# A change to a kernel

A Trainium2 kernel in raw Bass. Each change is traced through the code before it is run; then its result is given, and at the end why.

## The inputs

The reference program's inputs, by name, type and shape:

~~~text
x: float32 [8, 112, 256]
ctx_512: float32 [8, 375, 128]
mask_BxSxS_ik0: int32 [8, 112, 112]
mask_Bx1xS2_if1: int32 [8, 1, 375]
L0_xattn_Wq: float32 [256, 256]
L0_xattn_bq: float32 [256]
L0_xattn_Wk: float32 [128, 256]
L0_xattn_bk: float32 [256]
L0_xattn_Wv: float32 [128, 256]
L0_xattn_bv: float32 [256]
L0_xattn_Wo: float32 [256, 256]
L0_xattn_bo: float32 [256]
L1_xattn_Wq: float32 [256, 256]
L1_xattn_bq: float32 [256]
L1_xattn_Wk: float32 [128, 256]
L1_xattn_bk: float32 [256]
L1_xattn_Wv: float32 [128, 256]
L1_xattn_bv: float32 [256]
L1_xattn_gamma: float32 [256]
L1_xattn_beta: float32 [256]
L2_xattn_Wq: float32 [256, 256]
L2_xattn_bq: float32 [256]
L2_xattn_Wk: float32 [128, 256]
L2_xattn_bk: float32 [256]
L2_xattn_Wv: float32 [128, 256]
L2_xattn_bv: float32 [256]
L2_xattn_Wo: float32 [256, 256]
L2_xattn_bo: float32 [256]
L3_xattn_norm_g: float32 [256]
L3_xattn_norm_b: float32 [256]
L3_xattn_sa_kv: float32 [6, 256, 2048]
L3_xattn_sa_q: float32 [6, 256, 1024]
L3_xattn_sa_ow: float32 [6, 1024, 256]
L3_xattn_sa_ob: float32 [6, 256]
L3_xattn_ca_kv: float32 [6, 128, 2048]
L3_xattn_ca_q: float32 [6, 256, 1024]
L3_xattn_ca_ow: float32 [6, 1024, 256]
L3_xattn_ca_ob: float32 [6, 256]
L3_xattn_ff_w1: float32 [6, 256, 1024]
L3_xattn_ff_b1: float32 [6, 1024]
L3_xattn_ff_w2: float32 [6, 1024, 256]
L3_xattn_ff_b2: float32 [6, 256]
L3_xattn_pre_g: float32 [6, 256]
L3_xattn_pre_b: float32 [6, 256]
~~~

## The kernel

This version passes the check below. Parts that the changes do not touch are left out, as marked.

~~~python
import concourse.bass as bass
from concourse import mybir
from contextlib import ExitStack
def attention_layers(nc, x, ctx_nat, ctx_tr, self_mask, ctx_mask, front, dec, out):
    f32, f32r, i32 = mybir.dt.float32, mybir.dt.float32r, mybir.dt.int32
    ALU, ACT, AX = mybir.AluOpType, mybir.ActivationFunctionType, mybir.AxisListType
    ds = bass.ds
    B, S, E = x.shape
    _, S2, C = ctx_nat.shape
    L, _, HDIM = dec["sa_q"].shape
    P = 128
    EK = E // P
# ... lines 13 to 15 left out
    FC = dec["ff_w1"].shape[2] // P
    NB = 2
    PAIRS = B // NB
    T2 = NB * S
    KJ = 3
    KR = S2 // KJ
    G = 4
    GB = H // G
    SG = NB * GB
# ... lines 25 to 27 left out
    FRONT_SCALE = float(E) ** -0.5
    SCALE = float(D) ** -0.5
    MASKED = -1.0e9 / SCALE
    NU = PAIRS
    assert B == NU * NB and NU % 2 == 0
    FRONT_TR = ("proj0", "sum0")
# ... lines 34 to 42 stand in the diff
    QC = {"proj0": V2, "proj1": 1 + V2, "tr0": 0, "tr1": 0}
    QC_SETS = (("proj0", "proj1"), ("tr0", "tr1"))
    QC_FILLS = HALF // 2
    Q_END = 1 + V2 + QC_FILLS + HC
# ... lines 47 to 49 left out
    PROBS = 6
    ROWS = H * S
    TB = ROWS // P
    NT = NB * TB
    HALVES = 4
    HT = NT // HALVES
# ... lines 56 to 82 left out
    FRONT_LOOP, START, MAIN_LOOP = range(3)
    class Place:
        def __init__(self, part, it=0):
            self.part, self.it, self.n = part, it, {}
            self.self_0 = NT if part == 2 else 0
            self.tr_0 = QC_FILLS + HALVES if part == 2 else 0
        def base(self, name):
            if self.part == FRONT_LOOP:
                return 0
            if self.part == START:
                return FRONT[name]
            return FRONT[name] + BETWEEN.get(name, 0) + self.it * MAIN[name]
        def at(self, name, k):
            return self.base(name) + k
        def emptied(self, name, k):
            return self.base(name) + k + 1
        def next(self, name):
            self.n[name] = self.n.get(name, 0) + 1
            return self.n[name] - 1
        def check(self):
            want = (FRONT, BETWEEN, MAIN)[self.part]
            for name, n in self.n.items():
                assert n == want[name], (name, n, want[name])
    def rounds_in(it):
# ... lines 107 to 109 left out
        first = LAYER_ROUNDS * (l + 1) + ITERATION_ROUNDS * p
# ... lines 111 to 114 left out
    with scope:
        def sb(name, shape, dt=f32):
            return scope.enter_context(nc.sbuf_tensor(name, shape, dt))
        def in_one_place(name, name_r, shape, dt=f32, dt_r=f32r):
            with nc.sbuf_tensor(name, shape, dt) as first:
                pass
            return first, sb(name_r, shape, dt_r)
        def sem(name):
            return scope.enter_context(nc.semaphore(name))
        ident = sb("ident", [P, P])
# ... lines 125 to 127 left out
        ctxT = sb("ctxT", [P, B * S2])
# ... lines 129 to 140 left out
        norm = sb("norm", [P, 2, EK])
# ... lines 142 to 144 left out
        stats = sb("stats", [S, NB, 6])
        mv2 = sb("mv", [S, NU, NB, 2])
        mv = mv2[:, 0]
        veps = sb("veps", [S, NU, NB])
        rstd2 = sb("rstd", [S, NU, NB])
# ... lines 150 to 161 left out
        tn, tn_next = (q_flat[0:S, n:n + NB * E].rearrange("p (b e) -> p b e", b=NB) for n in (0, FC * T2))
# ... lines 163 to 165 left out
        prob = sb("prob", [P, PROBS, G * S])
# ... lines 167 to 172 left out
        negmax = sb("negmax", [P, G * SG + NT])
        total = sb("total", [P, G * SG + NT])
        rtotal = sb("rtotal", [P, G * SG + NT])
        smask = sb("smask", [S, NB, S], i32)
        sbias = sb("sbias", [S, NB, S])
        cmask, cbias = in_one_place("cmask", "cbias", [P, NB, S2], i32, f32)
        def heads(a, first):
            return a.rearrange("p b (h s) -> p h b s", h=H)[:, first:first + G - 1:2]
        def context_rows(m, g):
            b, first = m // (HALVES // NB), m % (HALVES // NB) * HT * P
            return cT[:, b, first:first + HT * P].rearrange("p (t q) -> p t q", q=P)[:, :, g * R:(g + 1) * R]
        FW = 2 * EK * E + 2 * E
        fw = [q_flat[:, 0:FW], q_flat[:, FW:2 * FW], oT[:, :, :].rearrange("p c t -> p (c t)")[:, 0:FW]]
        fwq = [a[:, 0:EK * E].rearrange("p (k n) -> p k n", k=EK) for a in fw]
        fwo = [a[:, EK * E:2 * EK * E].rearrange("p (k n) -> p k n", k=EK) for a in fw]
        fwk = [a[:, 2 * EK * E:2 * EK * E + E] for a in fw]
        fwv = [a[:, 2 * EK * E + E:FW] for a in fw]
        f1_flat, f2_flat, co_flat, cq_flat, wo_flat, kT_flat = (
            a[:, :, :].rearrange("p k n -> p (k n)") for a in (f_1, f_2, c_o, c_q, w_o, kT))
        low_0, low_1 = before_low[:, 0, :], before_low[:, 1, :]
        pT_rest = pT[:, 1, :, :].rearrange("p t k -> p (t k)")
        prob_flat = prob[:, :, :].rearrange("p i k -> p (i k)")
        k_end, q_end = NB * EK * S2, NB * EK * S2 + EK * T2
        def by_chunk(a):
            return a.rearrange("p (k n) -> p k n", k=EK)
# ... lines 198 to 204 stand in the diff
        ftnT = [tnT] + [by_chunk(f1_flat[:, u * EK * T2:(u + 1) * EK * T2]) for u in range(1, NU)]
        faT = [tnT_next] + [by_chunk(kT_flat[:, u * EK * T2:(u + 1) * EK * T2]) for u in range(NU - 1)]
        fcT = [kT_flat[:, 6 * T2:7 * T2], kT_flat[:, 7 * T2:8 * T2], f1_flat[:, 8 * T2:9 * T2], low_1[:, NB * E:NB * E + T2]]
        ftw = [tw, by_batch(f2_flat[0:S, k_end:k_end + NB * E]), by_batch(low_0[0:S, 5 * E:7 * E]), by_batch(low_1[0:S, 0:NB * E])]
        fctxN = [ctx4[0:KR, :, :, :].rearrange("p b j c -> p (b j c)")[:, u * NB * KJ * C:(u + 1) * NB * KJ * C]
                 .rearrange("p (b j c) -> p b j c", b=NB, j=KJ) for u in range(NU)]
        fcmask = [a[:, u % 2 * NB * S2:(u % 2 + 1) * NB * S2].bitcast(i32).rearrange("p (b s) -> p b s", b=NB)
# ... lines 212 to 217 stand in the diff
        ready = {n: sem(f"{n}_ready") for n in banks}
        taken = {n: sem(f"{n}_taken") for n in banks if "score" not in n}
# ... lines 220 to 225 stand in the diff
        ctx_masked = sem("ctx_masked")
        ctx_loaded = sem("ctx_loaded")
        smask_loaded = sem("smask_loaded")
        cmask_loaded = sem("cmask_loaded")
        smask_used = sem("smask_used")
        cbias_written = sem("cbias_written")
# ... lines 232 to 234 left out
        pool_step = sem("pool_step")
# ... lines 236 to 238 left out
        tn_ready = sem("tn_ready")
# ... lines 240 to 246 left out
        turned = sem("turned")
        pool_passed = sem("pool_passed")
        split_ready = sem("split_ready")
        high_ready = sem("high_ready")
        tn_full_ready = sem("tn_full_ready")
        tn_high_ready = sem("tn_high_ready")
        tn_low_ready = sem("tn_low_ready")
        stage_step = sem("stage_step")
        parts_ready = sem("parts_ready")
# ... lines 256 to 264 stand in the diff
            def load_pair_x(u):
                sp.dma_start(ftw[u][:, :, :], x[ds(u * NB, NB)].rearrange("b s e -> s b e")).then_inc(x_loaded, 16)
            def load_pair_fmask(u):
                sp.dma_start(fcmask[u], ctx_mask[ds(u * NB, NB)].partition_broadcast(P)).then_inc(fmask_loaded, 16)
# ... lines 269 to 311 left out
            def load_small(l):
# ... lines 313 to 316 left out
                sp.dma_start(o_bias[:, 2, :], dec["ff_b2"][ds(l, 1)].partition_broadcast(S)).then_inc(loaded["small"], 16)
            def load_out_bias(n, name, l):
                sp.dma_start(o_bias[:, n, :], dec[name][ds(l, 1)].partition_broadcast(S)).then_inc(loaded[name], 16)
            def load_rows(indices, rows):
                for n, a in zip(indices, rows):
                    sp.dma_start(fbias[:, n, :], a.partition_broadcast(KR)).then_inc(rows_loaded, 16)
# ... lines 323 to 335 stand in the diff
                if n == 0:
                    for u in range(NU):
                        load_pair_ctx(u)
                    load_rows(range(5), (front[0]["bo"], front[2]["bo"], front[1]["bv_row"], front[1]["gamma"],
# ... lines 340 to 345 stand in the diff
            load_first(w_vq[:, 1, :, :], "sa_q", "first_w_q")
            load_first(w_vq[:, 0, :, :], "sa_v", "first_w_v")
            load_raw(0)
            load_ca(0)
            load_out_bias(0, "sa_ob", 0)
            load_out_bias(1, "ca_ob", 0)
            load_small(0)
            for r in range(LAYER_ROUNDS):
                store_parts(r)
                if r < LAYER_ROUNDS - 1:
# ... lines 356 to 362 stand in the diff
            load_pair_ctx4(0)
            sp.wait_ge(ready["proj1"], Place(START).at("proj1", HC))
            load_raw(LAYER_ROUNDS)
            for it in range(L * PAIRS):
                at = Place(MAIN_LOOP, it)
# ... lines 368 to 394 left out
                if new_layer:
                    load_ca(l + 1)
                    load_c_q_o(l + 1)
                    sp.wait_ge(taken["proj1"], at.emptied("proj1", FF_OUT + 1))
                    load_small(l + 1)
            sp.wait_ge(taken["proj1"], Place(MAIN_LOOP, L * PAIRS).emptied("proj1", 0))
            sp.dma_start(out.rearrange("b s e -> s b e"), t_all[:, :, :]).then_inc(stored, 16)
            sp.wait_ge(stored, 16)
# ... lines 403 to 419 stand in the diff
                k = at.next("stats")
                pool.wait_ge(stats_ready, at.at("stats", k + 1))
                pool.tensor_tensor(veps[:, u], mv2[:, u, :, 1], eps[:, which, :], ALU.add).then_inc(pool_step, 1)
                pool.wait_ge(pool_step, at.at("pool", at.next("pool") + 1))
                pool.tensor_tensor(rstd2[:, u], veps[:, u], minus_half[:, :], ALU.pow).then_inc(rstd_ready, 1)
            def add_bias(bias, tw=tw):
# ... lines 426 to 431 stand in the diff
                pool.wait_ge(stage_step, r + 1)
                pool.tensor_tensor(stage_parts[:, 1, :], stage[:, 1, :], stage_parts[:, 0, :].bitcast(f32), ALU.subtract)\
                    .then_inc(parts_ready, 1)
            def load_parts(it, which, name):
                l = min(it // PAIRS, L - 1)
# ... lines 437 to 443 stand in the diff
                add_bias(fbias[0:S, 0, :], ftw[u])
            for r in range(LAYER_ROUNDS):
                parts_of_weights(r)
# ... lines 447 to 455 stand in the diff
                pool.wait_ge(mv_ready, at.at("norm", k + 1))
                b = slice(k % NB, k % NB + 1)
                pool.tensor_tensor(veps[:, 0, b], mv2[:, 0, b, 1], eps[:, 0, b], ALU.add).then_inc(pool_step, 1)
                pool.wait_ge(pool_step, at.at("pool", at.next("pool") + 1))
                pool.tensor_tensor(rstd2[:, 0, b], veps[:, 0, b], minus_half[:, b], ALU.pow).then_inc(deviation_ready, 1)
# ... lines 461 to 526 left out
        def _(pe):
            def fill(at, name):
                if name in taken:
                    pe.wait_ge(taken[name], at.emptied(name, at.next(name)))
                return banks[name]
            def done(ins, name):
                ins.then_inc(ready[name], 1)
            def transposes_of(at, a, name="proj0"):
                bank = fill(at, name)
                for k in range(EK):
                    for b in range(NB):
                        ins = pe.transpose(bank[:, k * T2 + b * S:k * T2 + (b + 1) * S], a[:, b, k * P:(k + 1) * P],
                                           ident[0:S, 0:S])
                done(ins, name)
            def project(at, name, weights, moving):
                bank = fill(at, name)
                for k, (w, m) in enumerate(zip(weights, moving)):
                    ins = pe.matmul(bank[0:w.shape[1], 0:m.shape[1]], w, m, start=k == 0, stop=k == len(weights) - 1)
                done(ins, name)
            def out_rows(at, stationary, weights, written=0, slots=("proj1",), between=None):
                counts = dict(at.n)
                for b in range(NB):
                    if between and b == 1:
                        between()
                    if b < len(slots):
                        bank, col = fill(at, slots[b]), 0
                    else:
                        col = b * E
                    terms = [(a[:, b * S:(b + 1) * S], w) for a, w in zip(stationary, weights)]
                    for k, (a, w) in enumerate(terms):
                        if written and b == 0:
                            name, fills = f"proj{k // written % 2}", len(terms) // 2 // written
                            pe.wait_ge(taken[name], at.emptied(name, counts[name] - fills + k // written // 2 + 1))
# ... lines 560 to 594 stand in the diff
                            if (k - NB) // (NU * NB) == 1:
# ... lines 596 to 620 stand in the diff
                            name = f"tr{b}"
                            pe.wait_ge(prob_ready, at.at("prob", (n * NU + u) * NB + b + 1))
                            bank = fill(at, name)
                            for j in range(KJ):
                                ins = pe.transpose(bank[0:KR, j * S:(j + 1) * S],
                                                   fprob[NB * u + b][0:S, j * KR:(j + 1) * KR], ident[0:S, 0:S])
# ... lines 627 to 631 left out
                for u in range(NU):
                    for b in range(NB):
                        if n != 1:
                            pe.wait_ge(taken[f"tr{b}"], at.emptied(f"tr{b}", before.get(f"tr{b}", 0) + u + 1))
                        else:
                            pe.wait_ge(prob_ready, at.at("prob", (n * NU + u) * NB + b + 1))
                        project(at, f"sum{b}", [fctxN[u][:, b, j, :] for j in range(KJ)],
                                [probT[:, b, j, u * S:(u + 1) * S] for j in range(KJ)])
                for u in range(NU):
# ... lines 641 to 663 stand in the diff
                    pe.wait_ge(tn_ready, at.at("tn", NB * n + b + 1))
                    for k in range(EK):
                        ins = pe.transpose(bank[:, k * T2 + b * S:k * T2 + (b + 1) * S], a[:, b, k * P:(k + 1) * P],
                                           ident[0:S, 0:S])
                done(ins, name)
# ... lines 669 to 677 left out
            def emptied(at, *names):
                for name in names:
                    pe.wait_ge(taken[name], at.emptied(name, at.n[name]))
# ... lines 681 to 687 left out
            OUT_SLOTS = ("sum1", "proj1")
# ... lines 689 to 748 left out
            for l in range(L):
                for p in range(PAIRS):
# ... lines 751 to 848 left out
                    out_rows(at, [oT[:, c, :] for c in range(HC)], [c_o[:, c, :] for c in range(HC)], written=2,
                             slots=OUT_SLOTS)
# ... lines 851 to 871 left out
                    out_rows(at, [hT[:, c, :] for c in range(FC)], [f_2[:, c, :] for c in range(FC)], written=1,
                             slots=OUT_SLOTS, between=between)
# ... lines 874 to 876 left out
        def _(act):
            def filled(at, name):
                act.wait_ge(ready[name], at.at(name, at.next(name) + 1))
                return banks[name]
            def copy(o, i):
                return act.activation(o, i, ACT.Copy)
            def plus(o, i, bias):
                return act.activation(o, i, ACT.Identity, bias=bias)
            def softmax_row(at, k, o, i, scale, col):
                act.wait_ge(negmax_ready, at.at("negmax", k + 1))
                rows = o.shape[0]
                act.activation(o, i, ACT.Exp, bias=negmax[0:rows, col:col + 1], scale=scale,
                               accum_out=total[0:rows, col:col + 1]).then_inc(exp_ready, 1)
            act.wait_ge(setup_done, 1)
            at = Place(FRONT_LOOP)
            for n in range(3):
# ... lines 893 to 902 stand in the diff
                        if n != 1:
                            softmax_row(at, k, fprob[m][0:S, 0:S2], fprob[m][0:S, 0:S2], -1.0, m)
                        else:
                            bank = banks[f"score{b}"]
                            act.wait_ge(negmax_ready, at.at("negmax", k + 1))
                            for j in range(KJ):
                                col = NU * NB + KJ * m + j
                                ins = act.activation(fprob[m][0:KR, j * S:(j + 1) * S], bank[0:KR, j * S:(j + 1) * S],
# ... lines 911 to 929 stand in the diff
                        copy(probT[:, 0, :, u * S:(u + 1) * S], bank[0:KR, 0:KJ * S].rearrange("p (j s) -> p j s", j=KJ))\
                            .then_inc(taken["tr0"], 1)
                for u in range(NU):
                    bank = filled(at, "sum0")
# ... lines 934 to 941 stand in the diff
                    ins = act.activation(o[:, k, :], bank[:, k * T2:(k + 1) * T2], ACT.Identity,
                                         scale=scale_bias[:, 0, k:k + 1], bias=scale_bias[:, 1, k:k + 1])
                    if to_parts:
# ... lines 945 to 1067 left out
        def _(dve):
            def filled(at, name):
                dve.wait_ge(ready[name], at.at(name, at.next(name) + 1))
                return banks[name]
# ... lines 1072 to 1074 left out
            def link(at, ins):
                ins.then_inc(dve_step, 1)
                linked(at)
            def linked(at):
                gate(dve_step, at.at("dve", at.next("dve") + 1))
            def plus(o, i, bias):
                return dve.tensor_scalar(o, i, bias, None, ALU.add)
# ... lines 1082 to 1092 left out
            def normalise(o, a, b, u=0):
                return dve.tensor_scalar(o, a[:, b, :], mv2[:, u, b, 0:1], rstd2[:, u, b:b + 1], ALU.subtract, ALU.mult)
# ... lines 1095 to 1109 left out
            first = t_all[:, 0:NB, :]
            dve.wait_ge(setup_done, 1)
            at = Place(FRONT_LOOP)
            dve.wait_ge(x_loaded, 16 * NU)
            for n in range(3):
# ... lines 1115 to 1124 stand in the diff
                    for b in range(NB):
                        m = NB * u + b
# ... lines 1127 to 1133 stand in the diff
                            bank = filled(at, f"score{b}")
                            link(at, dve.reduce_max(rtotal[0:KR, columns_of(m)],
                                                    bank[0:KR, 0:KJ * S].rearrange("p (j s) -> p j s", j=KJ), AX.X))
                            dve.tensor_scalar(negmax[0:KR, columns_of(m)], rtotal[0:KR, columns_of(m)], -FRONT_SCALE,
                                              None, ALU.mult).then_inc(negmax_ready, 1)
# ... lines 1139 to 1150 stand in the diff
                        m = NB * u + b
                        dve.wait_ge(exp_ready, at.at("exp", (n * NU + u) * NB + b + 1))
                        if n != 1:
                            link(at, dve.reciprocal(rtotal[0:S, m:m + 1], total[0:S, m:m + 1]))
                            dve.tensor_scalar(fprob[m][0:S, 0:S2], fprob[m][0:S, 0:S2], rtotal[0:S, m:m + 1], None,
                                              ALU.mult).then_inc(prob_ready, 1)
                        else:
                            link(at, dve.reciprocal(rtotal[0:KR, columns_of(m)], total[0:KR, columns_of(m)]))
                            dve.tensor_tensor(probT[:, b, :, u * S:(u + 1) * S],
# ... lines 1160 to 1177 stand in the diff
                        dve.tensor_copy(probT[:, 1, :, u * S:(u + 1) * S],
                                        bank[0:KR, 0:KJ * S].rearrange("p (j s) -> p j s", j=KJ)).then_inc(taken["tr1"], 1)
                for u in range(NU):
                    bank = filled(at, "sum1")
                    dve.tensor_copy(fcT[u][:, S:T2], bank[:, 0:S]).then_inc(taken["sum1"], 1)
                    if n == 2:
                        if u == 0:
                            dve.wait_ge(fmask_loaded, 16 * NU)
                        pair_ctx = ctxT[:, u * NB * S2:(u + 1) * NB * S2]
                        dve.scalar_tensor_tensor(pair_ctx, fcmask[u].rearrange("p b s -> p (b s)"), 0.0, pair_ctx,
# ... lines 1188 to 1215 stand in the diff
                    dve.wait_ge(tn_full_ready, EK * (done - 1) + k + 1)
                    ins = dve.tensor_copy(high[:, k, :], full[:, k, :])
                ins.then_inc(tn_high_ready, 1)
                gate(tn_high_ready, done)
                dve.tensor_tensor(low[:, :, :], full[:, :, :], high[:, :, :].bitcast(f32), ALU.subtract).then_inc(tn_low_ready, 1)
            def chunk(at, o, n):
                bank = filled(at, "proj1")
                dve.tensor_copy(o, bank[0:o.shape[0], 0:n]).then_inc(taken["proj1"], 1)
# ... lines 1224 to 1238 left out
            def self_maxima(at, g):
# ... lines 1240 to 1244 left out
                for h in range(G):
                    col = G * g + h
                    ins = dve.tensor_tensor_reduce(out=prob[0:S, k % PROBS, h * S:(h + 1) * S],
                                                   in0=banks[name][0:S, h * S:(h + 1) * S], in1=sbias[:, g // GB, :],
                                                   scale=-SCALE, scalar=3.4e38, op0=ALU.add, op1=ALU.min,
# ... lines 1250 to 1253 left out
                dve.tensor_copy(probT[0:S, 1, g // 2 % 2, :], bank[0:S, 0:G * S]).then_inc(taken["tr1"], 1)
# ... lines 1255 to 1333 left out
                            dve.tensor_copy(qcaT[:, n, :], bank[:, 0:T2]).then_inc(taken["sum1"], 1)
# ... lines 1335 to 1420 left out
_COLUMNS = ("bq", "bk", "bv", "ff_b1", "pre_g", "pre_b", "norm_g", "norm_b")
# ... lines 1422 to 1443 left out
    front = [{n: give(f"L{i}_{n}", (columns if n in _COLUMNS else _np.asarray)(inputs[f"L{i}_xattn_{n}"])) for n in names}
             for i, names in enumerate(_FRONT)]
# ... lines 1446 to 1451 left out
~~~

## The check

Each version is built for the chip and then run in the instruction-level simulator with its race detector on. The run must end, and the outputs must be finite and agree with the reference within bounds. A version can fail by a data race, a semaphore race, a deadlock, NaN or inf, wrong values, a read of memory that it has not written, or a refusal by the build. The simulator fills memory that was never written with NaN and refuses most reads of bytes that still belong to an earlier tile. The race detector takes semaphore waits and drains, with what follows from them, as order. Queue order serves between TensorE's matmuls and transposes, except in the row-tile case below; on another engine it does not order a compute instruction's write after an earlier compute instruction's read, whatever the distance. It also counts as data races, when nothing orders them, two engines on one PSUM bank and 32-partition quadrant, reads included; two matmuls from different row tiles of one tiling mode into one bank and quadrant; and two Pool instructions in which different Q7 cores both read or both write the same 16 partitions, the cores being counted from each operand's start partition. A wait on an engine's compute instruction covers its earlier compute instructions. Most reads of SBUF or PSUM bytes last written under another tensor's name are refused, padding included.

## Change 1, to the kernel above

~~~diff
--- before.py
+++ after.py
@@ -34,9 +34,11 @@
     IN_PARTS = [(l, name) for l in range(L) for name in ("sa_v", "sa_q", "sa_k")]
     LAYER_ROUNDS = EK * len(IN_PARTS) // L
     ITERATION_ROUNDS = 2
-    FRONT = {"proj0": 14 * NU - 3 * NU // 2, "proj1": 14 * NU, "score0": 3 * NU, "score1": 3 * NU, "tr0": 2 * NU,
-             "tr1": 2 * NU, "sum0": 3 * NU + 3 * NU // 2, "sum1": 3 * NU, "stats": NU, "tn": NU, "resid": 2 * NU, "negmax": 3 * NB * NU,
-             "exp": 3 * NB * NU, "prob": 3 * NB * NU, "rtotal": 0, "turned": 0, "dve": (4 * NB + 2) * NU, "pool": NU, "high": 0, "tn_high": 0, "norm": 0}
+    FRONT_OUT = ("sum1", "proj1")
+    FRONT_VALUES = (("proj0", "proj1"), ("tr0", "tr1"))
+    FRONT = {"proj0": 11 * NU // 2, "proj1": 11 * NU // 2, "score0": 3 * NU, "score1": 3 * NU, "tr0": 6 * NU,
+             "tr1": 3 * NU, "sum0": 3 * NU + 3 * NU // 2, "sum1": 3 + 3 * NU + 3 * NU // 2, "stats": NU, "tn": NU, "resid": 2 * NU, "negmax": 3 * NB * NU,
+             "exp": 3 * NB * NU, "prob": 3 * NB * NU, "rtotal": 0, "turned": 0, "dve": (4 * NB + 1) * NU, "pool": 2 * NU + 1, "high": 0, "tn_high": 0, "norm": 0}
     SELF_MASKED = -1.0e30
     HALF = HC // 2
     SA_OUT = 0
@@ -198,7 +200,9 @@
         def by_batch(a):
             return a.rearrange("p (b e) -> p b e", b=NB)
         own = (v_all, f2_flat, cq_flat, wo_flat)
-        fkT = [a[:, 0:k_end].rearrange("p (b k n) -> p b k n", b=NB, k=EK) for a in own]
+        fqk = [a[:, 0:T2] for a in own]
+        fbk = [a[0:1, T2:2 * T2] for a in own]
+        fbk_col = [a[0:S, T2:T2 + NB] for a in own]
         ftn = [by_batch(a[0:S, 0:NB * E]) for a in own]
         fqT = [by_chunk(a[:, k_end:q_end]) for a in (v_all, None, cq_flat, wo_flat) if a is not None]
         fqT.insert(1, by_chunk(f1_flat[:, 0:EK * T2]))
@@ -212,6 +216,10 @@
                   for u, a in enumerate((co_flat, co_flat, pT_rest, pT_rest))]
         fprob = [prob_flat[:, m * S2B:(m + 1) * S2B] for m in range(NB * NU - 1)] + [pT_rest[:, 2 * NB * S2:2 * NB * S2 + S2B]]
         fcol = sb("fcol", [P, 3, 3, EK])
+        gain = sb("gain", [P, 2, EK])
+        spare = NB * E + T2
+        fwkT = low_1[:, spare:spare + EK * C].rearrange("p (k c) -> p k c", k=EK)
+        ones = low_1[0:1, spare + EK * C:spare + EK * C + KR]
         fbias = before_low[0:KR, 0, 0:5 * E].rearrange("p (a n) -> p a n", a=5)
         banks = {n: scope.enter_context(nc.psum_tensor(n, [P, 512], f32))
                  for n in ("proj0", "proj1", "score0", "score1", "tr0", "tr1", "sum0", "sum1")}
@@ -220,6 +228,9 @@
         setup_ids = sem("setup_ids")
         setup_done = sem("setup_done")
         front_loaded = [sem(f"front_loaded{n}") for n in range(3)]
+        front_q_loaded = [sem(f"front_q_loaded{n}") for n in range(3)]
+        ctxT_loaded = sem("ctxT_loaded")
+        ident_ready = sem("ident_ready")
         rows_loaded = sem("rows_loaded")
         x_loaded = sem("x_loaded")
         fmask_loaded = sem("fmask_loaded")
@@ -256,9 +267,10 @@
         parts_stored = sem("parts_stored")
         stored = sem("stored")
         SMALL = 4
-        FRONT_DMAS = (8, 6, 7)
+        FRONT_Q_DMAS = 4
+        FRONT_DMAS = (3, 2, 3)
         CTX_DMAS = GROUPS * (NB + 1)
-        ROW_DMAS = 7
+        ROW_DMAS = 9
         block = scope.enter_context(nc.Block())
         @block.sync
         def _(sp):
@@ -323,13 +335,14 @@
             for u in range(NU):
                 load_pair_x(u)
             for n in range(3):
-                here = front_loaded[n]
-                sp.dma_start(fwq[n], front[n]["Wq"].rearrange("(k p) n -> p k n", p=P)).then_inc(here, 16)
-                sp.dma_start(fwk[n], front[n]["Wk"]).then_inc(here, 16)
+                first, here = front_q_loaded[n], front_loaded[n]
+                sp.dma_start(fwq[n], front[n]["Wq"].rearrange("(k p) n -> p k n", p=P)).then_inc(first, 16)
+                sp.dma_start(fwk[n], front[n]["Wk"]).then_inc(first, 16)
+                for j, name in enumerate(("bq", "bk")):
+                    sp.dma_start(fcol[:, n, j, :], front[n][name]).then_inc(first, 16)
                 if n == 0:
-                    sp.dma_start(ctxT[:, :], ctx_tr).then_inc(here, 16)
-                for j, name in enumerate(("bq", "bk", "bv")):
-                    sp.dma_start(fcol[:, n, j, :], front[n][name]).then_inc(here, 16)
+                    sp.dma_start(ctxT[:, :], ctx_tr).then_inc(ctxT_loaded, 16)
+                sp.dma_start(fcol[:, n, 2, :], front[n]["bv"]).then_inc(here, 16)
                 sp.dma_start(fwv[n], front[n]["Wv"]).then_inc(here, 16)
                 if n != 1:
                     sp.dma_start(fwo[n], front[n]["Wo"].rearrange("(k p) n -> p k n", p=P)).then_inc(here, 16)
@@ -340,6 +353,9 @@
                                          front[1]["beta"]))
             for n, name in enumerate(("norm_g", "norm_b")):
                 sp.dma_start(norm[:, n, :], dec[name]).then_inc(rows_loaded, 16)
+            for n, name in enumerate(("gamma", "beta")):
+                sp.dma_start(gain[:, n, :], front[1][name].rearrange("(k p) -> p k", p=P),
+                             allow_slow_non_contiguous=True).then_inc(rows_loaded, 16)
             load_pair_smask(0)
             for u in range(NU):
                 load_pair_fmask(u)
@@ -356,7 +372,8 @@
                     load_raw(r + 1)
             sp.wait_ge(parts_stored, 16 * LAYER_ROUNDS)
             load_first(stage[:, :, :], "sa_k", "first_w_k")
-            sp.wait_ge(taken["proj1"], Place(START).emptied("proj1", 0))
+            for name in FRONT_OUT:
+                sp.wait_ge(taken[name], Place(START).emptied(name, 0))
             load_w_o(0)
             load_c_q_o(0)
             load_pair_cmask(0)
@@ -403,17 +420,18 @@
         @block.gpsimd
         def _(pool):
             pool.memset(ident[:, :], 0.0).then_inc(setup_ids, 1)
+            pool.wait_ge(setup_ids, 1)
+            pool.affine_select(out=ident[:, :], in_=ident[:, :], compare_op=ALU.not_equal, fill=1.0, base=0,
+                               pattern=[[-1, P]], channel_multiplier=1).then_inc(ident_ready, 1)
             pool.memset(eps[:, 0, :], 1e-5)
             pool.memset(eps[:, 1, :], 1e-6)
             pool.memset(minus_half[:, :], -0.5)
-            pool.memset(cbias[:, :, :], 0.0)
+            pool.memset(ones, 1.0)
             pool.memset(prob[:, :, :], 0.0)
             pool.memset(kT[:, 0, :], 0.0).then_inc(setup_ids, 1)
             pool.wait_ge(setup_ids, 2)
             pool.tensor_copy(ctx_parts[:, :, :, S2:S2E], kT[:, 0, 0:2 * NB * (S2E - S2)]
-                             .rearrange("p (n b s) -> p n b s", n=2, b=NB))
-            pool.affine_select(out=ident[:, :], in_=ident[:, :], compare_op=ALU.not_equal, fill=1.0, base=0,
-                               pattern=[[-1, P]], channel_multiplier=1).then_inc(setup_done, 1)
+                             .rearrange("p (n b s) -> p n b s", n=2, b=NB)).then_inc(setup_done, 1)
             for name in taken:
                 pool.sem_inc(taken[name], 1)
             def inverse_std(at, which, u=0):
@@ -426,6 +444,9 @@
                 pool.tensor_tensor(tw[:, :, :], tw[:, :, :], bias.unsqueeze(1).broadcast_to([S, NB, E]), ALU.add)\
                     .then_inc(resid_ready, 1)
             pool.wait_ge(rows_loaded, 16 * ROW_DMAS)
+            at = Place(FRONT_LOOP)
+            pool.tensor_tensor(fbias[0:S, 1, :], fbias[0:S, 1, :], fbias[0:S, 4, :], ALU.add).then_inc(pool_step, 1)
+            pool.wait_ge(pool_step, at.at("pool", at.next("pool") + 1))
             def parts_of_weights(r):
                 pool.wait_ge(loaded["stage"], 16 * (r + 1))
                 pool.tensor_copy(stage_parts[:, 0, :], stage[:, 1, :]).then_inc(stage_step, 1)
@@ -437,7 +458,6 @@
                 pool.wait_ge(parts_stored, 16 * LAYER_ROUNDS * (l + 1))
                 o = w_kf_parts if which == "sa_k" else w_vq_parts
                 pool.dma_start(o[:, :, :, :], stored_parts[l, which]).then_inc(loaded[name], 16)
-            at = Place(FRONT_LOOP)
             for u in range(NU):
                 name = FRONT_TR[u % 2]
                 pool.wait_ge(ready[name], at.at(name, u // 2 + 1))
@@ -447,9 +467,10 @@
             for u in range(NU):
                 inverse_std(at, 1, u)
             for u in range(NU):
-                name = FRONT_TR[u % 2]
-                before = {"proj0": 9 * NU - NU, "sum0": 2 * NU + NU}[name]
-                pool.wait_ge(ready[name], at.at(name, before + u // 2 + 1))
+                pool.wait_ge(tn_ready, at.at("tn", u + 1))
+                pool.tensor_tensor(ftw[u][:, :, :], ftn[u][:, :, :], fbias[0:S, 3, :].unsqueeze(1).broadcast_to([S, NB, E]),
+                                   ALU.mult).then_inc(pool_step, 1)
+                pool.wait_ge(pool_step, at.at("pool", at.next("pool") + 1))
                 add_bias(fbias[0:S, 1, :], ftw[u])
             def inverse_deviation(at):
                 k = at.next("norm")
@@ -560,35 +581,58 @@
                         ins = pe.matmul(bank[0:S, col:col + E], a, w, start=k == 0, stop=k == len(terms) - 1)
                     if b >= NB - len(slots):
                         done(ins, slots[b - NB + len(slots)])
-            pe.wait_ge(setup_done, 1)
+            pe.wait_ge(ident_ready, 1)
             at = Place(FRONT_LOOP)
             pe.wait_ge(x_loaded, 16 * NU)
+            outs = []
             for n in range(3):
-                before = at.n.get("proj1", 0)
-                pe.wait_ge(front_loaded[n], 16 * FRONT_DMAS[n])
                 for u in range(NU):
                     if n == 1:
-                        pe.wait_ge(taken["proj1"], at.emptied("proj1", before - NU + u + 1))
+                        name, fills = outs[u]
+                        pe.wait_ge(taken[name], at.emptied(name, fills))
                     if n == 2:
                         pe.wait_ge(tn_ready, at.at("tn", u + 1))
-                    transposes_of(at, ftw[u], FRONT_TR[u % 2])
+                    transposes_of(at, ftn[u] if n == 2 else ftw[u], FRONT_TR[u % 2])
                 turned_to = {name: at.n[name] - NU // 2 for name in FRONT_TR}
-                start = {f"proj{e}": at.n.get(f"proj{e}", 0) for e in range(EK)}
+                outs = []
+                pe.wait_ge(front_q_loaded[n], 16 * FRONT_Q_DMAS)
+                bank = fill(at, "sum1")
+                for e in range(EK):
+                    ins = pe.transpose(bank[:, e * C:(e + 1) * C], fwk[n][:, e * P:(e + 1) * P], ident[:, :])
+                done(ins, "sum1")
+                keys_turned = at.n["sum1"]
                 def front_query(u):
                     name = FRONT_TR[u % 2]
                     pe.wait_ge(taken[name], at.emptied(name, turned_to[name] + u // 2 + 1))
                     for e in range(EK):
                         project(at, f"proj{e}", [fwq[n][:, k, e * P:(e + 1) * P] for k in range(EK)],
                                 [ftnT[u][:, k, :] for k in range(EK)])
-                def front_keys(u):
+                        queried[u, e] = at.n[f"proj{e}"]
+                queried, keyed = {}, {}
+                def front_keyed(u):
+                    for e in range(EK):
+                        pe.wait_ge(taken[f"proj{e}"], at.emptied(f"proj{e}", queried[u, e]))
+                    if u == 0:
+                        pe.wait_ge(taken["sum1"], at.emptied("sum1", keys_turned))
+                    bank = fill(at, "tr0")
+                    for e in range(EK):
+                        ins = pe.matmul(bank[:, 0:T2], fwkT[:, e, :], fqT[u][:, e, :], start=e == 0, stop=e == EK - 1)
+                    if n == 1:
+                        for e in range(EK):
+                            ins = pe.matmul(bank[0:1, T2:2 * T2], fcol[:, n, 1, e:e + 1], fqT[u][:, e, :],
+                                            start=e == 0, stop=e == EK - 1)
+                    else:
+                        for b in range(NB):
+                            for e in range(EK):
+                                ins = pe.matmul(bank[0:S, T2 + b:T2 + b + 1], fqT[u][:, e, b * S:(b + 1) * S],
+                                                fcol[:, n, 1, e:e + 1], start=e == 0, stop=e == EK - 1)
+                    done(ins, "tr0")
+                    keyed[u] = at.n["tr0"]
+                def front_scores(u):
+                    pe.wait_ge(taken["tr0"], at.emptied("tr0", keyed[u]))
+                    if n == 0 and u == 0:
+                        pe.wait_ge(ctxT_loaded, 16)
                     for b in range(NB):
-                        for e in range(EK):
-                            project(at, f"proj{e}", [fwk[n][:, e * P:(e + 1) * P]],
-                                    [ctxT[:, ds((u * NB + b) * S2, S2)]])
-                def front_scores(u):
-                    for b in range(NB):
-                        for name in start:
-                            pe.wait_ge(taken[name], at.emptied(name, start[name] + (1 + NB) * u + 2 + b))
                         name = f"score{b}"
                         k = (n * NU + u) * NB + b
                         if k >= NB:
@@ -596,25 +640,28 @@
                                 pe.wait_ge(exp_ready, at.at("exp", k - NB + 1))
                             else:
                                 pe.wait_ge(negmax_ready, at.at("negmax", k - NB + 1))
+                        bank = fill(at, name)
+                        query = fqk[u][:, b * S:(b + 1) * S]
+                        first = (u * NB + b) * S2
                         if n != 1:
-                            project(at, name, [fqT[u][:, e, b * S:(b + 1) * S] for e in range(EK)],
-                                    [fkT[u][:, b, e, :] for e in range(EK)])
+                            ins = pe.matmul(bank[0:S, 0:S2], query, ctxT[:, ds(first, S2)], start=True, stop=True)
                         else:
-                            bank = banks[name]
                             for j in range(KJ):
-                                for e in range(EK):
-                                    ins = pe.matmul(bank[0:KR, j * S:(j + 1) * S], fkT[u][:, b, e, j * KR:(j + 1) * KR],
-                                                    fqT[u][:, e, b * S:(b + 1) * S], start=e == 0, stop=e == EK - 1)
-                            done(ins, name)
+                                o = bank[0:KR, j * S:(j + 1) * S]
+                                pe.matmul(o, ones, fbk[u][:, b * S:(b + 1) * S], start=True, stop=False)
+                                ins = pe.matmul(o, ctxT[:, ds(first + j * KR, KR)], query, start=False, stop=True)
+                        done(ins, name)
                 front_query(0)
-                front_keys(0)
                 for u in range(NU):
                     if u + 1 < NU:
                         front_query(u + 1)
-                    front_scores(u)
-                    if u + 1 < NU:
-                        front_keys(u + 1)
+                    front_keyed(u)
+                    if u > 0:
+                        front_scores(u - 1)
+                front_scores(NU - 1)
+                pe.wait_ge(front_loaded[n], 16 * FRONT_DMAS[n])
                 before = dict(at.n)
+                valued = {}
                 if n != 1:
                     for u in range(NU):
                         for b in range(NB):
@@ -641,23 +688,31 @@
                     for b in range(NB):
                         pe.wait_ge(taken[f"sum{b}"], at.emptied(f"sum{b}", before.get(f"sum{b}", 0) + u + 1))
                     if n != 1:
-                        for e in range(EK):
-                            project(at, f"proj{e}", [fwv[n][:, e * P:(e + 1) * P]], [fcT[u][:, :]])
+                        for e, name in enumerate(FRONT_VALUES[u % 2]):
+                            project(at, name, [fwv[n][:, e * P:(e + 1) * P]], [fcT[u][:, :]])
+                            valued[u, e] = name, at.n[name]
                     else:
-                        bank = fill(at, "proj1")
+                        name = FRONT_OUT[u % 2]
+                        bank = fill(at, name)
                         for b in range(NB):
                             o = bank[0:S, b * E:(b + 1) * E]
                             pe.matmul(o, fcT[u][:, b * S:(b + 1) * S], fwv[n], start=True, stop=False)
                             for j in range(KJ):
                                 ins = pe.matmul(o, probT[:, b, j, u * S:(u + 1) * S], fbias[0:KR, 2, :], start=False,
                                                 stop=j == KJ - 1)
-                        done(ins, "proj1")
+                        done(ins, name)
+                        outs.append((name, at.n[name]))
                 if n != 1:
                     for u in range(NU):
-                        pe.wait_ge(taken["proj0"], at.emptied("proj0", before["proj0"] + u + 1))
-                        out_rows(at, [faT[u][:, e, :] for e in range(EK)], [fwo[n][:, e, :] for e in range(EK)])
+                        for e in range(EK):
+                            name, fills = valued[u, e]
+                            pe.wait_ge(taken[name], at.emptied(name, fills))
+                        name = FRONT_OUT[u % 2]
+                        out_rows(at, [faT[u][:, e, :] for e in range(EK)], [fwo[n][:, e, :] for e in range(EK)], slots=(name,))
+                        outs.append((name, at.n[name]))
             at.check()
-            pe.wait_ge(taken["proj1"], Place(START).emptied("proj1", 0))
+            for name in FRONT_OUT:
+                pe.wait_ge(taken[name], Place(START).emptied(name, 0))
             def normed(at, n, name, a=tn):
                 bank = fill(at, name)
                 for b in range(NB):
@@ -893,10 +948,14 @@
                 def front_query(u):
                     bank = filled(at, "proj0")
                     plus(fqT[u][:, 0, :], bank[:, 0:T2], fcol[:, n, 0, 0:1]).then_inc(taken["proj0"], 1)
-                def front_keys(u):
-                    for b in range(NB):
-                        bank = filled(at, "proj0")
-                        plus(fkT[u][:, b, 0, :], bank[:, 0:S2], fcol[:, n, 1, 0:1]).then_inc(taken["proj0"], 1)
+                def front_keyed(u):
+                    bank = filled(at, "tr0")
+                    ins = copy(fqk[u], bank[:, 0:T2])
+                    if n == 1:
+                        ins = copy(fbk[u], bank[0:1, T2:2 * T2])
+                    else:
+                        ins = copy(fbk_col[u], bank[0:S, T2:T2 + NB])
+                    ins.then_inc(taken["tr0"], 1)
                 def front_softmax(u):
                     for b in range(NB):
                         m, k = NB * u + b, (n * NU + u) * NB + b
@@ -911,19 +970,28 @@
                                                      ACT.Exp, bias=negmax[0:KR, col:col + 1], scale=FRONT_SCALE,
                                                      accum_out=total[0:KR, col:col + 1])
                             ins.then_inc(exp_ready, 1)
-                act.wait_ge(front_loaded[n], 16 * FRONT_DMAS[n])
                 for u in range(NU):
                     name = FRONT_TR[u % 2]
                     bank = filled(at, name)
-                    copy(ftnT[u][:, :, :].rearrange("p k t -> p (k t)"), bank[:, 0:EK * T2]).then_inc(taken[name], 1)
+                    if n != 2:
+                        copy(ftnT[u][:, :, :].rearrange("p k t -> p (k t)"), bank[:, 0:EK * T2]).then_inc(taken[name], 1)
+                    else:
+                        for k in range(EK):
+                            ins = act.activation(ftnT[u][:, k, :], bank[:, k * T2:(k + 1) * T2], ACT.Identity,
+                                                 scale=gain[:, 0, k:k + 1], bias=gain[:, 1, k:k + 1])
+                        ins.then_inc(taken[name], 1)
+                if n == 1:
+                    act.wait_ge(rows_loaded, 16 * ROW_DMAS)
+                act.wait_ge(front_q_loaded[n], 16 * FRONT_Q_DMAS)
                 front_query(0)
-                front_keys(0)
                 for u in range(NU):
                     if u + 1 < NU:
                         front_query(u + 1)
-                    front_softmax(u)
-                    if u + 1 < NU:
-                        front_keys(u + 1)
+                    front_keyed(u)
+                    if u > 0:
+                        front_softmax(u - 1)
+                front_softmax(NU - 1)
+                act.wait_ge(front_loaded[n], 16 * FRONT_DMAS[n])
                 if n != 1:
                     for u in range(NU):
                         bank = filled(at, "tr0")
@@ -934,8 +1002,9 @@
                     copy(fcT[u][:, 0:S], bank[:, 0:S]).then_inc(taken["sum0"], 1)
                 if n != 1:
                     for u in range(NU):
-                        bank = filled(at, "proj0")
-                        plus(faT[u][:, 0, :], bank[:, 0:T2], fcol[:, n, 2, 0:1]).then_inc(taken["proj0"], 1)
+                        name = FRONT_VALUES[u % 2][0]
+                        bank = filled(at, name)
+                        plus(faT[u][:, 0, :], bank[:, 0:T2], fcol[:, n, 2, 0:1]).then_inc(taken[name], 1)
             def normed(at, o, scale_bias, name, to_parts=False):
                 bank = filled(at, name)
                 for k in range(EK):
@@ -1115,10 +1184,6 @@
                 def front_query(u):
                     bank = filled(at, "proj1")
                     plus(fqT[u][:, 1, :], bank[:, 0:T2], fcol[:, n, 0, 1:2]).then_inc(taken["proj1"], 1)
-                def front_keys(u):
-                    for b in range(NB):
-                        bank = filled(at, "proj1")
-                        plus(fkT[u][:, b, 1, :], bank[:, 0:S2], fcol[:, n, 1, 1:2]).then_inc(taken["proj1"], 1)
                 def columns_of(m):
                     return slice(NU * NB + KJ * m, NU * NB + KJ * (m + 1))
                 def front_maxima(u):
@@ -1127,7 +1192,8 @@
                         if n != 1:
                             k = at.next(f"score{b}")
                             gate(ready[f"score{b}"], at.at(f"score{b}", k + 1))
-                            dve.tensor_tensor_reduce(out=fprob[m][0:S, 0:S2], in0=banks[f"score{b}"][0:S, 0:S2], in1=cbias[0:S, b, :],
+                            dve.tensor_tensor_reduce(out=fprob[m][0:S, 0:S2], in0=banks[f"score{b}"][0:S, 0:S2],
+                                                     in1=fbk_col[u][:, b:b + 1].broadcast_to([S, S2]),
                                                      scale=-FRONT_SCALE, scalar=3.4e38, op0=ALU.add, op1=ALU.min,
                                                      accum_out=negmax[0:S, m:m + 1]).then_inc(negmax_ready, 1)
                         else:
@@ -1139,12 +1205,7 @@
                 def front_normalise(u):
                     wait_rstd(at)
                     for b in range(NB):
-                        ins = dve.scalar_tensor_tensor(ftn[u][:, b, :], ftw[u][:, b, :], mv2[:, u, b, 0:1], fbias[0:S, 3, :],
-                                                       ALU.subtract, ALU.mult)
-                    link(at, ins)
-                    for b in range(NB):
-                        ins = dve.scalar_tensor_tensor(ftw[u][:, b, :], ftn[u][:, b, :], rstd2[:, u, b:b + 1], fbias[0:S, 4, :],
-                                                       ALU.mult, ALU.add)
+                        ins = normalise(ftn[u][:, b, :], ftw[u], b, u)
                     ins.then_inc(tn_ready, 1)
                 def front_probabilities(u):
                     for b in range(NB):
@@ -1160,18 +1221,19 @@
                                               fprob[m][0:KR, 0:KJ * S].rearrange("p (j s) -> p j s", j=KJ),
                                               rtotal[0:KR, columns_of(m)].unsqueeze(2).broadcast_to([KR, KJ, S]), ALU.mult)\
                                 .then_inc(prob_ready, 1)
+                dve.wait_ge(front_q_loaded[n], 16 * FRONT_Q_DMAS)
+                bank = filled(at, "sum1")
+                dve.tensor_copy(fwkT.rearrange("p k c -> p (k c)"), bank[:, 0:EK * C]).then_inc(taken["sum1"], 1)
+                front_query(0)
+                front_query(1)
+                for u in range(NU):
+                    if u + 2 < NU:
+                        front_query(u + 2)
+                    front_maxima(u)
+                    if u > 0:
+                        front_probabilities(u - 1)
+                front_probabilities(NU - 1)
                 dve.wait_ge(front_loaded[n], 16 * FRONT_DMAS[n])
-                if n == 1:
-                    dve.wait_ge(rows_loaded, 16 * ROW_DMAS)
-                front_query(0)
-                front_keys(0)
-                for u in range(NU):
-                    if u + 1 < NU:
-                        front_query(u + 1)
-                    front_maxima(u)
-                    if u + 1 < NU:
-                        front_keys(u + 1)
-                    front_probabilities(u)
                 if n != 1:
                     for u in range(NU):
                         bank = filled(at, "tr1")
@@ -1188,28 +1250,31 @@
                                                  ALU.not_equal, ALU.mult).then_inc(ctx_masked, 1)
                 if n != 1:
                     for u in range(NU):
-                        bank = filled(at, "proj1")
-                        plus(faT[u][:, 1, :], bank[:, 0:T2], fcol[:, n, 2, 1:2]).then_inc(taken["proj1"], 1)
+                        name = FRONT_VALUES[u % 2][1]
+                        bank = filled(at, name)
+                        plus(faT[u][:, 1, :], bank[:, 0:T2], fcol[:, n, 2, 1:2]).then_inc(taken[name], 1)
                 for u in range(NU):
                     if n != 1:
                         dve.wait_ge(resid_ready, at.at("resid", at.next("resid") + 1))
-                    bank = filled(at, "proj1")
+                    name = FRONT_OUT[u % 2]
+                    bank = filled(at, name)
                     dve.tensor_tensor(t_all[:, u * NB:(u + 1) * NB, :] if n == 2 else ftw[u][:, :, :],
                                       bank[0:S, 0:NB * E].rearrange("p (b e) -> p b e", b=NB),
-                                      ftw[u][:, :, :], ALU.add).then_inc(taken["proj1"], 1)
+                                      ftw[u][:, :, :], ALU.add).then_inc(taken[name], 1)
                     if n == 2 and u == 0:
-                        dve.wait_ge(taken["proj1"], at.emptied("proj1", at.n["proj1"]))
+                        dve.wait_ge(taken[name], at.emptied(name, at.n[name]))
                         both_averages(START_PLACE, first)
                     if n == 2 and u == 1:
                         normed(START_PLACE, first)
                     if n == 1:
-                        dve.wait_ge(taken["proj1"], at.emptied("proj1", at.n["proj1"]))
+                        dve.wait_ge(taken[name], at.emptied(name, at.n[name]))
                         statistics(at, ftw[u], u)
                         if u > 0:
                             front_normalise(u - 1)
                 if n == 1:
                     front_normalise(NU - 1)
-            dve.wait_ge(taken["proj1"], Place(START).emptied("proj1", 0))
+            for name in FRONT_OUT:
+                dve.wait_ge(taken[name], Place(START).emptied(name, 0))
             def parts_of_normed(at, full, high, low):
                 done = at.at("tn_high", at.next("tn_high") + 1)
                 for k in range(EK):
~~~

### Trace

1. Hunks in order.
 - Constants: `FRONT_OUT`, `FRONT_VALUES` and new `FRONT` totals.
 - Views: `fkT` goes; `fqk`, `fbk` and `fbk_col` lie at the start of each `own[u]`, beside the old `ftn`.
 - New `gain`, plus `fwkT` and `ones` in `low_1` after `fcT[3]`.
 - New semaphores `front_q_loaded`, `ctxT_loaded`, `ident_ready`; new DMA counts.
 - SP: DMAs split over those semaphores, two `gain` loads, two `taken` waits.
 - Pool: `ident` earlier, `ones` memset, `cbias` memset removed, `fbias[1] += fbias[4]`, and a new multiply from `ftn` into `ftw`.
 - PE: turned `Wk`, `front_keyed`, new scores, rotating banks.
 - ACT: `front_keyed`, gain and bias while copying the turned rows.
 - DVE: key projection removed, `fwkT` copy, `normalise` into `ftn`, rotating banks.

2. Totals. The four-entry lists (`own`, `fcT`) give NU = 4, with NB = 2 and EK = 2. `proj0`: 12 queries + 6 turns + 4 values = 22 = 11·4/2. `proj1`: 12 + 4 + 6 outputs = 22. `tr0`: 12 keyed + 8 probability transposes + 4 values = 24 = 6·4. `tr1`: 8 + 4 = 12. `sum0`: 12 + 6 = 18. `sum1`: 3 + 12 + 6 = 21. Pool: 1 + 4 + 4 = 9 = 2·4 + 1. The DVE total drops by the one `link` per pair removed from `front_normalise`. All agree. `fill(at, "score0")` counts nothing, because `taken` has no score names.

3. DMA counts. `front_q_loaded[n]` gets `Wq`, `Wk`, `bq`, `bk` = 4. `front_loaded` gets `bv`, `Wv`, then `Wo` where `n != 1`; the totals 3, 2, 3 match. `rows_loaded` rises from 7 to 9 with two `gain` loads. ACT waits `16 * ROW_DMAS` at n = 1, before its n = 2 use of `gain`. `ctxT` is waited once by PE before its first score. These close.

4. Setup. Pool's `memset(ident)` makes `setup_ids` 1; `wait_ge(setup_ids, 1)` comes before the select, and the second increment is issued only after that wait. `ones` precedes `setup_done` on Pool. PE waits only `ident_ready`: may it read `ones` early? The first use is at n = 1, after ACT and DVE, which wait `setup_done`, have fed many `taken` waits. PE's first `fill` also needs Pool's `sem_inc`, which follows in Pool's program. Closed. The removed zero `cbias` no longer has its front reader, which now takes `fbk_col`.

5. Deadlock question. PE order: query 0, query 1, keyed 0, query 2, keyed 1, scores 0, query 3, keyed 2, scores 1, keyed 3, scores 2, scores 3. ACT: query 0, query 1, keyed 0, query 2, keyed 1, softmax 0, and so on in the same order. DVE: `fwkT` copy, queries 0, 1, 2, maxima 0, query 3, maxima 1, probabilities 0. PE's query 3 needs DVE's query 2, which DVE has passed before maxima 0. Scores 1 need `negmax` or `exp` from pair 0, produced without scores 1. No cycle appears.

6. PSUM banks. `tr0` is drained by ACT and `tr1` by DVE throughout the front; `sum1` and `proj1` by DVE; `proj0` by ACT. Each PE fill of these banks waits the earlier `taken`. In n = 1 the `outs[u]` pairs carry (name, fill count): u = 0 is `sum1`, u = 1 is `proj1`, u = 2 is `sum1`, u = 3 is `proj1`, so `emptied(name, fills)` names the right drain. In `front_keyed` each accumulation group closes before the next opens in its bank, which fits the Trainium skill's PSUM page on `first_mm` clearing a bank's bits.

7. `fqk` and `fbk_col` ordinary use. ACT copies them from `tr0`, the last copy incrementing `taken["tr0"]`; PE's `front_scores` waits `emptied("tr0", keyed[u])`. DVE reads `fbk_col` after the score's `ready`, which follows that PE wait. This closes for n = 0 through its own chain. For n = 1, the later write of `ftn[u]` by DVE follows the pair's outputs, hence its scores: closed.

8. Who else uses the start of `own[u]` in n = 2? `ftn = [by_batch(a[0:S, 0:NB * E]) for a in own]` and `fqk = [a[:, 0:T2] for a in own]` share partitions 0 to S−1 from column 0; `fbk_col` follows at `T2:T2 + NB`. Since both start at column 0, the overlap is certain whatever the widths.

9. Readers of `ftn[u]`: PE's `transposes_of(at, ftn[u] if n == 2 ...)` and Pool's new line `pool.tensor_tensor(ftw[u][:, :, :], ftn[u][:, :, :], fbias[0:S, 3, :]...)`, released by `pool.wait_ge(tn_ready, at.at("tn", u + 1))`. The writer after them is ACT, at n = 2: `ins = copy(fqk[u], bank[:, 0:T2])`, then `copy(fbk_col[u], ...)`.

10. Does anything make ACT's write wait for Pool's read? ACT's waits before `front_keyed(0)` in n = 2 are `filled` of the turned rows, `front_q_loaded[2]`, `filled("proj0")` and `filled("tr0")`. PE, before filling `tr0`, waits `tn_ready` 1 to 4, `taken` of `proj0`, `sum0`, `proj1`, `sum1`, `tr0`, and `front_q_loaded`. Those drains come from ACT and DVE. The PE read is thus ordered, but Pool's is not.

11. Indirect paths. Pool's signals around it are `rstd_ready` (all four `inverse_std` calls precede the multiplies), `pool_step`, which this code waits only on Pool, and `resid_ready`. DVE waits `resid_ready` only in the last residual loop, after the values of n = 2. DVE's n = 2 queries and maxima do not wait it. So `tn_ready` starts both sides: Pool's four multiplies and bias adds against PE's transposes and ACT's keyed copies. By hand: `tn_ready` = 4 releases PE's last turn; ACT may write `fqk[3]` over `wo_flat` while Pool's third step is still running. Pair 0 is likewise unordered: Pool's multiply 0 follows `inverse_std(3)` and `tn_ready` 1, while ACT's copy needs only PE. The architecture page of the Trainium skill says engines run in parallel and synchronise only through semaphores.

12. Other direction for `ftw`: PE now turns `ftn`, so Pool's write of `ftw[u]` meets only DVE's statistics and `normalise`, both before `tn_ready`. DVE's final add waits `resid_ready`. That side closes; only the `ftn` read stays open.

13. Forecast: counts, banks and waits otherwise close. Pool's read of `ftn[u]` against ACT's n = 2 write of `fqk[u]` and `fbk_col[u]` in the same bytes has no semaphore path on any schedule, so the detector should report a data race between Pool and ACT.

Verdict before the run: it fails with a data race (chance of passing: 5 in 100).

### Result

The version failed with a data race.

~~~text
RaceCondition: Single-core race (core 0)
WRITE(v) without proper synchronization with prior op READ(v) which is Pool instruction #40, but this WRITE is only synchronized with Pool instructions through #39.
Prior Instruction I-862 :  PL TensorTensor wait:S[tn_ready]>=1 out=[dt.float32@tw_set:[[512, 112], [1, 512]]] in=[dt.float32@v_set:[[2048, 112], [1, 512]], dt.float32@before_low_set+768:[[3584, 112], [0, 2], [1, 256]]] op=AluOpType.mult  update:S[pool_step]++1
Current Instruction I-24638 : ACT Activation wait:S[tr0_ready]>=15 out=[dt.float32@v_set:[[2048, 128], [1, 224]]] in=[dt.float32@tr0_set:[[512, 128], [1, 224]], 0, 1, 0] func=ActivationFunctionType.Copy 
~~~

## Trying a fix

Steps 9 to 11 found it. Pool #40 is the u = 0 multiply, reading `ftn[0]` (`v_set`) after `tn_ready` 1. I-24638 is ACT's n = 2 `copy(fqk[0], ...)`, at `tr0` fill 10 + 4 + 1 = 15. The repair must give ACT a wait on each pair's multiply.

~~~diff
--- before.py
+++ after.py
@@ -951,4 +951,6 @@
                 def front_keyed(u):
                     bank = filled(at, "tr0")
+                    if n == 2:
+                        act.wait_ge(pool_step, at.at("pool", NU + u + 2))
                     ins = copy(fqk[u], bank[:, 0:T2])
                     if n == 1:
~~~

Pool's front steps are one bias sum, four from `inverse_std`, then the multiplies, so multiply u raises `pool_step` to NU + u + 2: 6 to 9. The wait precedes both of ACT's copies. Pool waits for each step before issuing the next, so later increments are ordered after the counted ones. The multiplies need only `tn_ready`, so no cycle arises, and no total changes. The remaining risk is a second fault hidden behind this race, in values or left-out lines. Chance of passing: 82 in 100.

The patched version passed the check.

The run confirms that the wait orders this pair and adds no deadlock in the simulator; the patched version was not run on a chip. It cures the fault, giving up the overlap of ACT's n = 2 keyed copies with Pool's multiply. "must give ACT a wait on each pair's multiply" is too strong: `resid_ready` at NU + u + 1 serves too. "The multiplies need only `tn_ready`" is false: Pool's `stats_ready` waits come first. DVE's statistics at n = 1 meet them, so still no cycle arises.

## Why change 1 failed

A write over bytes that another engine reads needs a signal raised after that read; the check and the message set this rule. Before the change Pool never read `ftn`: DVE wrote and read it, and signalled `tn_ready` afterwards. A chip could be harmed too (not run): the architecture page calls unsynced concurrent access to the same memory a real hazard, and an early copy would corrupt the residual.

The trace in hindsight. The forecast was right. Steps 8 to 11 decided it. The message names pair 0, as the "Pair 0 is likewise unordered" sentence of step 11 says; the pair 3 case there was not reported by the run. Step 12 is false in "meets only DVE's statistics and `normalise`": PE's turns of `ftw[u]` at n = 1 and DVE's residual adds touch it as well, and the n = 1 ones come earlier, so its conclusion stands. Step 11 is false in "only in the last residual loop": under `if n != 1` DVE waits `resid_ready` at n = 0 too, but there for the first four bias adds, which precede the multiplies, so its conclusion stands as well. Step 2's totals recount correctly: 22, 22, 24, 12, 18, 21 and 9. The pass of the patched version settles the doubts on deadlock, setup and banks for the simulator only. Step 11 speaks for printed code, as parts of the kernel are left out.

To carry over. When a change gives another engine a read of a buffer that shares bytes with a later-written view, check that the later writer's waits include, directly or through another engine's waits, a signal raised after that new read, not only the signal that released it.
